# A change to a kernel

A Trainium2 kernel in raw Bass. Each change is traced through the code before it is run; then its result is given, and at the end why.

## The inputs

From the reference program:

~~~python
kernel_name = 'mk_gps_d2_gnn_r8_4cd7da'
~~~

The reference program's inputs, by name, type and shape:

~~~text
x: float32 [1024, 512]
src: int32 [33792]
dst: int32 [33792]
edge_attr_64: float32 [33792, 64]
L0_gnn_Wq: float32 [512, 512]
L0_gnn_bq: float32 [512]
L0_gnn_Wk: float32 [512, 512]
L0_gnn_bk: float32 [512]
L0_gnn_Wv: float32 [512, 512]
L0_gnn_bv: float32 [512]
L0_mix_w_qkv: float32 [512, 1536]
L0_mix_w_out: float32 [512, 512]
L0_mix_b_out: float32 [512]
L0_ffn_switch_w: float32 [16, 512]
L0_ffn_switch_b: float32 [16]
L0_ffn_expert_w: float32 [16, 512, 512]
L0_ffn_expert_b: float32 [16, 512]
L1_gnn_u: float32 [1, 16]
L1_gnn_W1: float32 [576, 1024]
L1_gnn_b1: float32 [1024]
L1_gnn_W2: float32 [1024, 512]
L1_gnn_b2: float32 [512]
L1_mix_base_centers: float32 [8, 16, 64]
L1_mix_center_deltas: float32 [8, 16, 64]
L1_mix_log_scales: float32 [8, 16]
L1_mix_log_amps: float32 [8, 16]
L1_mix_movement_scale_param: float32 [1]
L1_mix_temperature: float32 [1]
L1_mix_qkv_w: float32 [1536, 512]
L1_mix_out_w: float32 [512, 512]
L1_ffn_router_w: float32 [64, 512]
L1_ffn_w1: float32 [256, 512]
L1_ffn_b1: float32 [256]
L1_ffn_w2: float32 [512, 256]
L1_ffn_b2: float32 [512]
~~~

## The kernel

This version passes the check below. Parts that the changes do not touch are left out, as marked.

~~~python
from contextlib import ExitStack
import numpy as np
import concourse.bass as bass
from concourse import mybir
F32 = mybir.dt.float32
F32R = mybir.dt.float32r
I32 = mybir.dt.int32
BF16 = mybir.dt.bfloat16
U32 = mybir.dt.uint32
U16 = mybir.dt.uint16
ALU = mybir.AluOpType
ACT = mybir.ActivationFunctionType
AX = mybir.AxisListType.X
P = 128
N = 1024
D = 512
T = N // P
C = D // P
HALF = N // 2
TH = T // 2
EDGES = 33792
EK = 8
CHUNK = P * EK
NCH = EDGES // CHUNK
EA = 64
SCATTERS = EDGES // P
BATCH = 12
EXPERTS = 16
CAP = int(1.2 * N / EXPERTS)
SLOTS = EXPERTS * CAP
WRING = 6
E2 = 64
CAP2 = 512
HID = 1024
FFN = 256
HEADS = 8
PAIRS = HEADS // 2
HD = D // HEADS
SPLATS = 16
KROWS = 3 * SPLATS
MROWS = KROWS + 2
EPS = 1e-5
NEG = -1000000.0
BIG = 3.0e38
ATT_SCALE = float(1.0 / np.sqrt(np.float32(D)))
MIX_SCALE = 1.0 / float(np.sqrt(HD)) / N
K_ID, K_TRI, K_IOTA, K_ONE = 0, 128, 256, 384
K_TOK, K_REV16, K_REV64, K_LOQ, K_LOK, K_LO8, K_CUP, K_CDN, K_NHI = 512, 520, 536, 600, 601, 602, 610, 643, 676
K_COLS = 684
# ... lines 50 to 65 left out
    return t
def plan_jobs():
    jobs = []
    turn = [0]
    def add(*name, bank=None):
        if bank is None:
            bank = turn[0] % 8
            turn[0] += 1
        jobs.append((name, bank))
    add("span", bank=7)
    add("spanT", bank=7)
    for t in range(T):
        add("xT", 0, t, bank=t % 4)
    for m in range(C):
        add("G", m, bank=4 + m)
    for m in range(C):
        add("GK", m)
    add("VK")
    for m in range(C):
        add("M", m)
    for m in range(C):
        add("B", m)
    add("U")
    add("R")
    for m in range(C):
# ... lines 91 to 99 left out
    for it in range(T):
# ... lines 101 to 191 left out
WEIGHTS = [("mWk", 1, None), ("mWv", 3, None), ("mWo", 1, ("GK", 3)), ("mWqT", 3, ("VK",)),
# ... lines 193 to 196 left out
ROW_LOADS = [(0, 2), (2, 8), (8, 16)]
GROUPS = [((0, 2), (2, 4), (4, 6), (6, 8)), ((0, 4), (4, 7), (7, 8)), ((0, 4), (4, 8)), ((0, 4), (4, 7), (7, 8))]
def build(nc, a):
# ... lines 200 to 209 left out
    for name, _, _ in WEIGHTS:
        stage_of[name] = {"W1a": 2, "W2a": 3}.get(name, (loads[0] + loads[1]) % 2)
        place_of[name] = loads[stage_of[name]]
        loads[stage_of[name]] += 1
    last_staged = {name: max([i for i, (o, _, _) in enumerate(WEIGHTS[:windex[name]]) if stage_of[o] == stage_of[name]],
                             default=None) for name in windex}
    with ExitStack() as ctx:
        def sb(name, shape, dt=F32):
            return ctx.enter_context(nc.sbuf_tensor(name, shape, dt))
        def f32(ap):
            return ap[:].bitcast(F32)
        def sem(name):
            return ctx.enter_context(nc.semaphore(name))
        xn = sb("xn", [P, T, D])
        arena = sb("arena", [P, NCH * EK * (EA + 1)])
        wraw = sb("wraw", [P, 2, C * D])
        slot = [sb(f"slot{i}", [P, 2, C, D], F32R) for i in range(4)]
        xT = [sb(f"xT{i}", [P, 2, C, HALF], F32R) for i in range(2)]
        kst = sb("kst", [P, K_COLS])
        dstf = sb("dstf", [P, NCH, EK])
        key = sb("key", [P, SCATTERS], U32)
        rowa = sb("rowa", [P, D])
        rowb = sb("rowb", [P, D])
        agg = sb("agg", [P, T, EA])
        cols = sb("cols", [P, 176])
        keyring = sb("keyring", [P, 2, BATCH], U32)
        zero16 = sb("zero16", [P, 1], U16)
        spans = sb("spans", [P, 2, NCH])
        plan = sb("plan", [1, 2, T], I32)
        idx = sb("idx", [P, 2, T], U32)
        bank = ctx.enter_context(nc.psum_tensor("bank", [P, 8, 512], F32))
        iota = kst[:, K_IOTA:K_IOTA + P]
        ident = kst[:, K_ID:K_ID + P]
        tri = kst[:, K_TRI:K_TRI + P]
        ones = kst[:, K_ONE:K_ONE + P]
        zero_row = kst[0:1, K_TRI:K_TRI + 1].bitcast(BF16)[:, 0:1].to_broadcast([1, P])
        one_row = kst[0:1, K_ONE:K_ONE + 2 * P].bitcast(BF16)
        edges = arena[:, :].rearrange("p (c k d) -> p c k d", k=EK, d=EA + 1)
        AW = T * D
        xres = arena[:, 0:AW].rearrange("p (t d) -> p t d", t=T)
        scores = arena[:, AW:3 * AW].rearrange("p (t j) -> p t j", t=T)
        nadj = arena[:, 3 * AW:4 * AW].bitcast(U16).rearrange("p (t j) -> p t j", t=T)
        ering = arena[:, AW:AW + WRING * C * D].rearrange("p (w c d) -> p w c d", w=WRING, c=C)
        gath = arena[:, AW:2 * AW].rearrange("p (t d) -> p t d", t=T)
        aggT = arena[0:EA + 1, 2 * AW:2 * AW + N]
        w1e = arena[0:EA + 1, 2 * AW + N:2 * AW + 2 * N]
        vone = arena[:, AW:AW + T * HEADS * (HD + 1)].rearrange("p (t h m) -> p t h m", t=T, h=HEADS)
        otmp = arena[0:HD + 1, 3 * AW - 2 * N:3 * AW].rearrange("p (r i) -> p r i", r=2)
        pring = arena[:, 3 * AW:4 * AW].rearrange("p (r i) -> p r i", r=4)
        tail = arena[:, 4 * AW:4 * AW + 6 * P].rearrange("p (r t e) -> p r t e", r=6, t=T)
        big6 = arena[:, AW:AW + 8 * D].rearrange("p (r t e) -> p r t e", r=8, t=T)
        onehot = xn[:, 0:2, :].rearrange("p k (t n) -> p k t n", n=P)
        ecopy = xn[:, 2:4, :][:, :, 0:4 * (EA + 1)].rearrange("p k (t d) -> p k t d", t=4)
# ... lines 263 to 296 left out
        def dram(name, shape, dt=F32):
            return nc.dram_tensor(name, shape, dt, kind="Internal").ap()
        adjd = dram("not_adjacent", (N * N, 1), U16)
        xbuf = dram("expert_rows", (SLOTS + N, D))
# ... lines 301 to 305 left out
        w_in = [sem(f"w_in{i}") for i in range(4)]
        w_hi = sem("w_hi")
        w_split = sem("w_split")
        x_in = [sem(f"x_in{i}") for i in range(4)]
        const_in = sem("const_in")
        ids_in = sem("ids_in")
        rows_in = sem("rows_in")
        small_in = sem("small_in")
        edges_in = [sem(f"edges_in{i}") for i in range(3)]
        fills = sem("fills")
        adj_cleared = sem("adj_cleared")
        buf_cleared = sem("buf_cleared")
        keys_ready = sem("keys_ready")
        dst_ready = sem("dst_ready")
        key_copied = sem("key_copied")
        batch_ready = sem("batch_ready")
        scattered = [sem(f"scattered{i}") for i in range(2)]
        adj_in = sem("adj_in")
        xres_in = sem("xres_in")
        span_done = sem("span_done")
        plan_ready = sem("plan_ready")
        onehots = sem("onehots")
        edges_copied = sem("edges_copied")
# ... lines 329 to 368 left out
        def finished(eng, *name):
            eng.wait_ge(mm_done, index[name] + 1)
        def emptied(eng, *name):
            eng.wait_ge(evicted[bank_of[name]], turn_of[name] + 1)
        def group_number(layer, g):
            return sum(len(x) for x in GROUPS[:layer]) + g
        def at(*name):
            return bank[:, bank_of[name], :]
        def hl(buf, *where):
            return (buf[(slice(None), 0, *where)], buf[(slice(None), 1, *where)])
        hi_order = {}
        def hi_number(name):
            return hi_order[name]
# ... lines 382 to 391 left out
        def turned(t):
            return hl(xT[t // TH], slice(None), slice(t % TH * P, t % TH * P + P))
        def bankcols(name, t=None):
            return at(*name).rearrange("p (c s) -> p c s", c=C)
# ... lines 396 to 421 left out
        def _(sp):
# ... lines 423 to 444 left out
            }
            def load_weight(name):
                raw, arrived = staging[stage_of[name]], w_in[stage_of[name]]
                dst = raw.rearrange("p (c n) -> p c n", c=C)
                if last_staged[name] is not None:
                    sp.wait_ge(w_split, last_staged[name] + 1)
                if name == "F":
                    sp.dma_start(raw[:, 0:C * FFN].rearrange("p (c n) -> p c n", c=C),
                                 a["w1T"].rearrange("(c p) n -> p c n", p=P)).then_inc(arrived, 16)
                    sp.dma_start(raw[:, C * FFN:2 * C * FFN].rearrange("p (c n) -> p c n", c=2),
                                 a["w2T"].rearrange("(c p) n -> p c n", p=P)).then_inc(arrived, 16)
                else:
                    sp.dma_start(dst, wsrc[name]).then_inc(arrived, 16)
            load_weight("mWk")
            sp.wait_ge(dst_ready, 1)
            sp.wait_ge(keys_ready, 1)
            load_weight("mWv")
            sp.wait_ge(fills, 2)
            sp.dma_start(adjd.rearrange("(p a j) b -> p a (j b)", p=P, a=T),
                         agg[:, :, :].rearrange("p t e -> p (t e)").bitcast(U16).unsqueeze(1)
                         .to_broadcast([P, T, N])).then_inc(adj_cleared, 16)
            sp.dma_start(xbuf[0:SLOTS].rearrange("(p e) d -> p e d", p=CAP),
                         rowb[0:CAP, :].unsqueeze(1).to_broadcast([CAP, EXPERTS, D])).then_inc(buf_cleared, 16)
            for name, dst in (("bq_col", bqc), ("bk_col", bkc)):
                sp.dma_start(dst, a[name]).then_inc(small_in, 16)
            sp.dma_start(swT[:, :, :], a["swT"].rearrange("(c p) e -> p c e", p=P)).then_inc(small_in, 16)
            sp.dma_start(sbrow[:, :], a["L0_ffn_switch_b"].rearrange("(a e) -> a e", a=1)
                         .to_broadcast([P, EXPERTS])).then_inc(small_in, 16)
            sp.dma_start(f1c, a["ffn_b1_col"]).then_inc(small_in, 16)
            sp.dma_start(rowa[:, :], a["L0_gnn_bv"].rearrange("(a d) -> a d", a=1).to_broadcast([P, D])).then_inc(rows_in, 16)
            sp.wait_ge(buf_cleared, 16)
            sp.dma_start(rowb[:, :], a["L0_mix_b_out"].rearrange("(a d) -> a d", a=1).to_broadcast([P, D])).then_inc(rows_in, 16)
            ev = a["edge_attr_64"].rearrange("(c p k) d -> p c k d", p=P, k=EK)
            third = NCH // 3
            for i in range(3):
                for c in range(i * third, (i + 1) * third):
                    sp.dma_start(edges[:, c, :, 0:EA], ev[:, c]).then_inc(edges_in[i], 16)
            for name in ("mWo", "mWqT", "WqT", "WkT", "Wv"):
                load_weight(name)
            for n in range(T):
                emptied(sp, "seg", n)
            sp.dma_start(xres, a["x"].rearrange("(t p) d -> p t d", p=P)).then_inc(xres_in, 16)
            for i in range(2):
                sp.wait_ge(scattered[i], 16 * SCATTERS // 2)
            sp.dma_start(nadj, adjd.rearrange("(t p j) b -> p t (j b)", p=P, t=T)).then_inc(adj_in, 16)
            def load_expert(e):
                if e >= WRING:
                    finished(sp, "eY", e - WRING)
                sp.dma_start(ering[:, e % WRING], a["ewT"][e].rearrange("(c p) f -> p c f", p=P)).then_inc(ew_in[e % WRING], 16)
            def load_rows(group):
                lo, hi = ROW_LOADS[group]
                rows = f32(slot[2 + lo // 8])[0:CAP, :, :, :].rearrange("p v c d -> p (v c) d")[:, lo % 8:lo % 8 + hi - lo, :]
                sp.dma_start(rows, xbuf[lo * CAP:hi * CAP].rearrange("(e p) d -> p e d", p=CAP)).then_inc(xb_in[group], 16)
            def load_bias(e):
                if e >= 4:
                    emptied(sp, "eY", e - 4)
                sp.dma_start(eb[e % 4], a["L0_ffn_expert_b"][e:e + 1].to_broadcast([CAP, D])).then_inc(eb_in[e % 4], 16)
            sp.wait_ge(p_ready, T)
            for t in range(T):
# ... lines 504 to 526 left out
            sp.dma_start(ctr[:, 0:2, :, :], a["splat_ctr"]).then_inc(par_in, 16)
            sp.dma_start(par[:, 8, 0:1], a["L1_mix_movement_scale_param"].rearrange("(a b) -> a b", a=1).to_broadcast([P, 1])).then_inc(par_in, 16)
            sp.dma_start(par[:, 8, 1:2], a["L1_mix_temperature"].rearrange("(a b) -> a b", a=1).to_broadcast([P, 1])).then_inc(par_in, 16)
            sp.wait_ge(bias_added, 1)
            sp.dma_start(rowa[:, :], a["L1_gnn_b2"].rearrange("(a d) -> a d", a=1).to_broadcast([P, D])).then_inc(rowa_in, 16)
            sp.dma_start(rowb[:, :], a["L1_ffn_b2"].rearrange("(a d) -> a d", a=1).to_broadcast([P, D])).then_inc(rowb_in, 16)
            sp.wait_ge(res_ready, 2 * T)
            sp.dma_start(w1e[0:EA], a["L1_gnn_W1"][D:D + EA]).then_inc(w1e_in, 16)
            sp.dma_start(w1e[EA:EA + 1], a["L1_gnn_b1"].rearrange("(a n) -> a n", a=1)).then_inc(w1e_in, 16)
            for name in ("W1b", "W2b", "Lq", "Lk", "Lv", "Lo"):
                load_weight(name)
            for c in range(PAIRS):
# ... lines 539 to 549 left out
                if c == 0:
                    load_weight("F")
            sp.wait_ge(w_split, len(WEIGHTS))
            sp.dma_start(rwT, a["rwT"].rearrange("(c p) e -> p c e", p=P)).then_inc(rw_in, 16)
            ov = a["out"].rearrange("(t p) d -> t p d", p=P)
            for t in range(T):
                sp.wait_ge(y_ready, t + 1)
                sp.dma_start(ov[t], xres[:, t, :]).then_inc(out_sent, 16)
            sp.wait_ge(out_sent, 16 * T)
        @blk.gpsimd
        def _(pool):
            pool.memset(zero16[:, :], 0).then_inc(fills, 1)
            pool.wait_ge(fills, 3)
            pool.wait_ge(adj_cleared, 16)
            pool.wait_ge(keys_ready, 1)
            def scatter_half(i, h):
                pool.tensor_copy(keyring[:, h, :], key[:, bass.ds(i * (2 * BATCH) + h * BATCH, BATCH)]).then_inc(key_copied, 1)
                pool.wait_ge(key_copied, i * 2 + (h + 1))
                pool.sem_inc(batch_ready, 1)
                for b in range(BATCH):
                    pool.indirect_dma_start(adjd, bass.IndirectOffsetOnAxis(ap=keyring[:, h, b:b + 1], axis=0),
                                            zero16[:, :], None).then_inc(scattered[h], 16)
            for h in range(2):
                scatter_half(0, h)
            with pool.Fori(1, SCATTERS // (2 * BATCH)) as i:
                for h in range(2):
                    pool.wait_ge(scattered[h], i * (16 * BATCH))
                    scatter_half(i, h)
            pool.wait_ge(buf_cleared, 16)
            pool.wait_ge(route_ready, 1)
            for t in range(T):
                pool.wait_ge(xn_ready, T + t + 1)
                pool.indirect_dma_start(xbuf, bass.IndirectOffsetOnAxis(ap=idx[:, 0, t:t + 1], axis=0),
                                        xn[:, t, :], None).then_inc(rows_sent, 16)
            pool.wait_ge(route_ready, 2)
            pool.wait_ge(y_out[0], 16 * EXPERTS // 2)
            pool.wait_ge(y_out[1], 16 * EXPERTS // 2)
            finished(pool, "eY", EXPERTS - 1)
            for t in range(T):
                pool.indirect_dma_start(gath[:, t, :], None, ybuf,
                                        bass.IndirectOffsetOnAxis(ap=idx[:, 1, t:t + 1], axis=0)).then_inc(gathered[t], 16)
            pool.wait_ge(rowa_in, 16)
            for t in range(T):
                pool.wait_ge(xn_ready, 2 * T + t + 1)
                pool.tensor_tensor(xres[:, t, :], xres[:, t, :], xn[:, t, :], ALU.add).then_inc(rows_added, 1)
            for t in range(T):
                pool.wait_ge(rows_added, t + 1)
                pool.tensor_tensor(xres[:, t, :], xres[:, t, :], rowa[:, :], ALU.add).then_inc(rows_added, 1)
        @blk.tensor
        def _(pe):
            def open_bank(*name):
                if turn_of[name]:
                    pe.wait_ge(evicted[bank_of[name]], turn_of[name])
                return at(*name)
            def close(ins):
                ins.then_inc(mm_done, 1)
            def mm3(out, L, R, start, stop, **kw):
                pe.matmul(out, L[1], R[0], start=start, stop=False, **kw)
                pe.matmul(out, L[0], R[0], start=False, stop=False, **kw)
                return pe.matmul(out, L[0], R[1], start=False, stop=stop, **kw)
            def turn_rows(layer, t):
                pe.wait_ge(xn_ready, layer * T + t + 1)
                o = open_bank("xT", layer, t)
                for c in range(C):
                    ins = pe.transpose(o[:, c * P:(c + 1) * P], xn[:, t, c * P:(c + 1) * P], ident)
                close(ins)
            def xt(t, c):
                return hl(xT[t // TH], c, slice(t % TH * P, t % TH * P + P))
            def sl(s, c, lo=0, hi=D):
                return hl(slot[s], c, slice(lo, hi))
            def product(name, L, R, ks=C, waits=None):
                o = open_bank(*name)
                for k in range(ks):
                    if waits:
                        waits(k)
                    ins = mm3(o, L(k), R(k), k == 0, k == ks - 1)
                close(ins)
            def chunk(c):
                return slice(c * P, (c + 1) * P)
            def router_logits(n, w):
                e = (EXPERTS, E2)[n]
                pe.wait_ge(router_split, n + 1)
                for th in range(2):
                    for t in range(th * TH, (th + 1) * TH):
                        emptied(pe, "xT", 2 * n + 1, t)
                    o = open_bank("lT", n, th)
                    for k in range(C):
                        ins = mm3(o[0:e, :], hl(w, k), hl(xT[th], k), k == 0, k == C - 1)
                    close(ins)
                name = "rt%d" % n
                o = open_bank(name)
                for t in range(T):
                    if t % TH == 0:
                        emptied(pe, "lT", n, t // TH)
                    ins = pe.transpose(o[:, t * e:(t + 1) * e], lT[n][:, chunk(t)], ident[0:e, 0:e])
                close(ins)
            pe.wait_ge(const_in, 16)
            pe.wait_ge(span_done, 1)
            o = open_bank("span")
            close(pe.transpose(o[0:2 * NCH, 0:P], spans[:, :, :].rearrange("p a c -> p (a c)"), ident))
            emptied(pe, "span")
            o = open_bank("spanT")
            close(pe.transpose(o[0:1, 0:2 * NCH], cols[0:2 * NCH, 172:173], ident[0:2 * NCH, 0:2 * NCH]))
            for t in range(T):
                turn_rows(0, t)
                for m in range(C):
                    if t == 0:
                        open_bank("G", m)
                    ins = pe.matmul(at("G", m), xn[:, t, chunk(m)], xn[:, t, :], start=t == 0, stop=t == T - 1)
                    if t == T - 1:
                        close(ins)
            for m in range(C):
                if m == 0:
                    pe.wait_ge(w_split, windex["mWk"] + 1)
                    for k in range(C):
                        emptied(pe, "G", k)
                product(("GK", m), lambda k: sl(0, k, m * P, m * P + P), lambda k: sl(1, k))
            pe.wait_ge(w_split, windex["mWv"] + 1)
            o = open_bank("VK")
            for p in range(C):
                for k in range(C):
# ... lines 671 to 673 left out
            close(ins)
            pe.wait_ge(w_split, windex["mWo"] + 1)
            emptied(pe, "VK")
            for p in range(C):
                product(("M", p), lambda k: sl(0, 0, p * P, p * P + P), lambda k: sl(1, p), ks=1)
            pe.wait_ge(w_split, windex["mWqT"] + 1)
            for p in range(C):
                emptied(pe, "M", p)
            for m in range(C):
                product(("B", m), lambda k: sl(3, k, m * P, m * P + P), lambda k: sl(2, k))
            pe.wait_ge(w_split, windex["WkT"] + 1)
            pe.wait_ge(small_in, 80)
            o = open_bank("U")
# ... lines 687 to 702 left out
                product(("A", m), lambda k: sl(0, k, m * P, m * P + P), lambda k: sl(2, k))
            for m in range(C):
                emptied(pe, "A", m)
            for t in range(T):
                emptied(pe, "xT", 0, t)
            for th in range(2):
                for c in range(C):
                    product(("Q", c, th), lambda k: sl(3, k, c * P, c * P + P), lambda k: hl(xT[th], k))
            for i in range(3):
                pe.wait_ge(edges_in[i], 16 * (NCH // 3))
            pe.wait_ge(plan_ready, 1)
            for k in range(2):
                pe.nop().then_inc(halves, 1)
            count = pe.alloc_register("pe_half_chunks")
            pe.reg_mov(count, 0)
            for n in range(T + 1):
                if n < T:
                    o = open_bank("seg", n)[0:EA + 1, 0:P]
                    pe.matmul(o, zero_row[:, 0:EA + 1], one_row[:, 0:P], start=True, stop=False)
                    first = pe.value_load(plan[0:1, 0, n:n + 1], min_val=0, max_val=NCH - 1)
                    end = pe.value_load(plan[0:1, 1, n:n + 1], min_val=1, max_val=NCH)
                    with pe.Fori(first, end) as c:
                        done = pe.snap(count, min_val=0, max_val=2 * T * NCH)
                        for k in range(2):
                            pe.wait_ge(onehots, done + (k + 1))
                            pe.wait_ge(edges_copied, done + (k + 1))
                            for j in range(4):
                                ins = pe.matmul(o, ecopy[:, k, j, :], onehot[:, k, j, :], start=False, stop=False)
# ... lines 731 to 740 left out
            for it in range(T):
                for jh in range(2):
                    product(("S", it, jh), lambda k: hl(slot[2 * (it // TH)], k, slice(it % TH * P, it % TH * P + P)),
                            lambda k: hl(xT[jh], k))
            pe.wait_ge(w_split, windex["Wv"] + 1)
            for t in range(T):
                product(("V", t), lambda k: xt(t, k), lambda k: sl(3, k))
# ... lines 748 to 829 left out
            for n, side in enumerate("qk"):
                pe.wait_ge(w_split, windex[("Lq", "Lk")[n]] + 1)
                for c in range(PAIRS + 1):
# ... lines 833 to 835 left out
                    if c > 0:
# ... lines 837 to 839 left out
                        for th in range(2):
# ... lines 841 to 843 left out
                            close(pe.matmul(o, cblk[:, c - 1, :], qsq[:, g % 2, 0, w], start=False, stop=True))
            def stack(s, c, rows, lo, hi):
                v = slot[s][:, :, :, :].rearrange("p a (b x) d -> p (a b) (x d)", x=2)
                return v[rows, c, lo:hi]
            def krows(h, n):
                return slice(64 * (h % 2), 64 * (h % 2) + n)
            def two(o, lhsT, s, c, rows):
                for jh in range(2):
                    ins = pe.matmul(bank[:, o + jh, :], lhsT, stack(s, c, rows, jh * HALF, (jh + 1) * HALF), start=True, stop=True)
                return ins
# ... lines 854 to 927 left out
        def send_y(act, e):
            emptied(act, "eY", e)
            act.dma_start(ybuf[e * CAP:(e + 1) * CAP], ey[e % 2]).then_inc(y_out[e % 2], 16)
        def vk_at(s, v, rows, cs):
            return s[rows, v, 0, :].rearrange("p (c e) -> p c e", c=C)[:, :, cs]
        @blk.scalar
        def _(act):
            steps = [0]
            def link(ins):
                steps[0] += 1
                ins.then_inc(achain, 1)
                act.wait_ge(achain, steps[0])
            def split_weight(name):
                i = windex[name]
                _, s, after = WEIGHTS[i]
                act.wait_ge(w_in[stage_of[name]], 16 * (place_of[name] + (2 if name == "F" else 1)))
                if after:
                    finished(act, *after)
                act.activation(slot[s][:, 0, :, :].rearrange("p c d -> p (c d)"), staging[stage_of[name]], ACT.Copy).then_inc(w_hi, 1)
            def hi(name, **kw):
                (h, _), src = target(name)
                finished(act, *name)
                act.activation(h, src, kw.pop("func", ACT.Copy), **kw).then_inc(hi_done, 1)
            def deviation(layer, g):
                w = slice(*GROUPS[layer][g])
                act.wait_ge(var_ready, group_number(layer, g) + 1)
                act.activation(rstd[:, w], rstd[:, w], ACT.Sqrt).then_inc(std_ready, 1)
# ... lines 955 to 980 left out
            emptied(act, "U")
            for th in range(2):
                for c in range(C):
                    hi(("Q", c, th), func=ACT.Identity, bias=ucol[:, c:c + 1])
            split_weight("Wv")
            act.wait_ge(small_in, 80)
            act.activation(swP[:, 0], swT[:, :, :], ACT.Copy).then_inc(router_hi, 1)
            emptied(act, "R")
            for i in range(3):
                act.wait_ge(edges_in[i], 16 * (NCH // 3))
            act.wait_ge(plan_ready, 1)
            count = act.alloc_register("act_half_chunks")
            act.reg_mov(count, 0)
            for n in range(T):
                first = act.value_load(plan[0:1, 0, n:n + 1], min_val=0, max_val=NCH - 1)
                end = act.value_load(plan[0:1, 1, n:n + 1], min_val=1, max_val=NCH)
                with act.Fori(first, end) as c:
                    done = act.snap(count, min_val=0, max_val=2 * T * NCH)
                    for k in range(2):
                        act.wait_ge(halves, done + (k + 1))
                        part = edges[:, bass.ds(c, 1), 4 * k:4 * k + 4, :].rearrange("p c k d -> p (c k) d")
                        act.activation(ecopy[:, k, :, :], part, ACT.Copy).then_inc(edges_copied, 1)
                    act.reg_add(count, count, 2)
            for n in range(T):
                emptied(act, "seg", n)
            for it in range(T):
                for jh in range(2):
                    finished(act, "S", it, jh)
                    act.activation(scores[:, it, jh * HALF:(jh + 1) * HALF], at("S", it, jh), ACT.Identity,
                                   bias=rcol[:, it:it + 1], scale=ATT_SCALE).then_inc(evicted[bank_of[("S", it, jh)]], 1)
            for t in range(T):
# ... lines 1012 to 1029 left out
            for th in range(2):
                finished(act, "lT", 0, th)
                act.activation(lT[0][:, th * HALF:(th + 1) * HALF], at("lT", 0, th)[0:EXPERTS, :], ACT.Copy).then_inc(evicted[bank_of[("lT", 0, th)]], 1)
            act.wait_ge(logit_ready, 1)
            act.activation(tail[:, 1], tail[:, 1], ACT.Exp).then_inc(lexp_done, 1)
            for e in range(EXPERTS):
                finished(act, "eT", e)
                if e >= 2:
                    finished(act, "eY", e - 2)
                act.activation(xbT[e % 2], at("eT", e)[:, 0:C * CAP].rearrange("p (c s) -> p c s", c=C), ACT.Copy).then_inc(evicted[bank_of[("eT", e)]], 1)
                if e >= 1:
                    send_y(act, e - 1)
# ... lines 1042 to 1092 left out
            for step in attention_steps():
# ... lines 1094 to 1105 left out
                if step[0] == "O" and step[2] == T - 1:
                    h = step[1]
                    finished(act, "O", h)
                    if h >= 2:
                        finished(act, "oU", h - 2)
                    act.activation(otmp[:, h % 2, :], bank[0:HD + 1, 6:8, :].rearrange("p a i -> p (a i)"), ACT.Copy).then_inc(evicted[6], 1)
                if step[0] == "oT":
                    finished(act, *step)
# ... lines 1114 to 1120 left out
            act.wait_ge(rw_in, 16)
            act.activation(rwP[:, 0], rwT, ACT.Copy).then_inc(router_hi, 1)
            for t in range(T):
                hi(("xT", 3, t))
            for th in range(2):
                finished(act, "lT", 1, th)
                act.activation(lT[1][:, th * HALF:(th + 1) * HALF], at("lT", 1, th)[0:E2, :], ACT.Copy).then_inc(evicted[bank_of[("lT", 1, th)]], 1)
            act.wait_ge(logit_ready, 2)
            act.activation(big6[:, 1], big6[:, 1], ACT.Exp).then_inc(lexp_done, 1)
# ... lines 1130 to 1135 left out
        def _(dve):
            steps = [0]
            def link(ins):
                steps[0] += 1
                ins.then_inc(chain, 1)
                dve.wait_ge(chain, steps[0])
            def split_weight(name):
                i = windex[name]
                s = WEIGHTS[i][1]
                dve.wait_ge(w_hi, i + 1)
                flat = slot[s][:, :, :, :].rearrange("p v c d -> p v (c d)")
                dve.tensor_tensor(flat[:, 1], staging[stage_of[name]], f32(flat[:, 0]), ALU.subtract).then_inc(w_split, 1)
            def lo(name, bias=None, op=ALU.add):
                (h, l), src = target(name)
                dve.wait_ge(hi_done, hi_number(name) + 1)
                if bias is None:
                    ins = dve.tensor_tensor(l, src, f32(h), ALU.subtract)
                else:
                    ins = dve.scalar_tensor_tensor(l, src, bias, f32(h), op, ALU.subtract)
                ins.then_inc(evicted[bank_of[name]], 1)
            def moments(t, src):
                link(dve.bn_stats(stat[:, t, :], src))
                return dve.bn_aggr(mv[:, t, :], stat[:, t, :])
            def variance(layer, g):
                w = slice(*GROUPS[layer][g])
                dve.tensor_scalar(rstd[:, w], mv[:, w, 1], EPS, None, ALU.add).then_inc(var_ready, 1)
            def normalise(layer, g, src):
                w = slice(*GROUPS[layer][g])
                dve.wait_ge(std_ready, group_number(layer, g) + 1)
                link(dve.reciprocal(rstd[:, w], rstd[:, w]))
                for t in range(*GROUPS[layer][g]):
                    dve.tensor_scalar(xn[:, t, :], src(t), mv[:, t, 0:1], rstd[:, t:t + 1], ALU.subtract, ALU.mult).then_inc(xn_ready, 1)
            dve.memset(agg[:, :, :].rearrange("p t e -> p (t e)").bitcast(U16), 1).then_inc(fills, 1)
            dve.memset(rowb[:, :], 0.0).then_inc(fills, 1)
            link(dve.memset(edges[:, :, :, EA:EA + 1], 1.0))
            dve.wait_ge(ids_in, 48)
            dve.scalar_tensor_tensor(key[:, :], srci, float(N), dsti, ALU.mult, ALU.add).then_inc(keys_ready, 1)
            dve.tensor_copy(dstf[:, :, :].rearrange("p c k -> p (c k)"), dstc).then_inc(dst_ready, 1)
            dve.wait_ge(dst_ready, 1)
            link(dve.tensor_reduce(spans[:, 0, :], dstf[:, :, :], AX, ALU.min))
            link(dve.tensor_reduce(spans[:, 1, :], dstf[:, :, :], AX, ALU.max))
            dve.tensor_scalar(spans[:, 0, :], spans[:, 0, :], -1.0, None, ALU.mult).then_inc(span_done, 1)
            for t in range(T):
                dve.wait_ge(x_in[t // 2], 16)
                link(moments(t, xn[:, t, :]))
                if t % 2:
                    variance(0, t // 2)
                    if t > 2:
                        normalise(0, t // 2 - 1, lambda t: xn[:, t, :])
            normalise(0, 3, lambda t: xn[:, t, :])
            finished(dve, "span")
            dve.tensor_reduce(cols[0:2 * NCH, 172:173], at("span")[0:2 * NCH, 0:P], AX, ALU.max).then_inc(evicted[bank_of[("span",)]], 1)
            finished(dve, "spanT")
            scratch = slot[2][0:1, :, :, :].rearrange("p v c d -> p (v c d)")
            span = scratch[:, 0:2 * NCH]
            dve.tensor_copy(span, at("spanT")[0:1, 0:2 * NCH]).then_inc(evicted[bank_of[("spanT",)]], 1)
            for t in range(T):
                lo(("xT", 0, t))
            emptied(dve, "spanT")
            near = [scratch[:, 128 + 512 * i:128 + 512 * i + T * NCH].rearrange("p (n c) -> p n c", c=NCH) for i in range(3)]
            got = [scratch[:, 2048 + 32 * i:2048 + 32 * i + T] for i in range(4)]
            def over_n(ap):
                return ap.unsqueeze(1).to_broadcast([1, T, NCH])
            def over_c(col):
                return kst[0:1, col:col + T].unsqueeze(2).to_broadcast([1, T, NCH])
            link(dve.tensor_tensor(near[0], over_n(f32(span[:, NCH:2 * NCH])), over_c(K_LO8), ALU.is_ge))
            link(dve.tensor_tensor(near[1], over_n(f32(span[:, 0:NCH])), over_c(K_NHI), ALU.is_ge))
            link(dve.tensor_tensor(near[2], f32(near[0]), f32(near[1]), ALU.mult))
            link(dve.tensor_tensor(near[0], f32(near[2]), over_n(kst[0:1, K_CUP:K_CUP + NCH]), ALU.mult))
# ... lines 1205 to 1236 left out
            finished(dve, "U")
            dve.tensor_copy(cols[:, 136:141], at("U")[:, 0:C + 1]).then_inc(evicted[bank_of[("U",)]], 1)
            emptied(dve, "U")
            finished(dve, "R")
            dve.wait_ge(adj_cleared, 16)
            for t in range(T):
                ins = dve.tensor_tensor_reduce(wdump, xn[:, t, :], at("R"), 1.0, 0.0, ALU.mult, ALU.add, rcol[:, t:t + 1])
# ... lines 1244 to 1247 left out
            for th in range(2):
                for c in range(C):
                    lo(("Q", c, th), bias=ucol[:, c:c + 1])
            split_weight("Wv")
            dve.wait_ge(router_hi, 1)
            dve.tensor_tensor(swP[:, 1], swT[:, :, :], f32(swP[:, 0]), ALU.subtract).then_inc(router_split, 1)
            def mean_features(n):
                finished(dve, "segT", n)
                o, c = at("segT", n), tmpc[:, n % 2:n % 2 + 1]
                link(dve.tensor_scalar(c, o[:, EA:EA + 1], 1.0, None, ALU.max))
                link(dve.reciprocal(c, c))
                dve.tensor_scalar(agg[:, n, :], o[:, 0:EA], c, None, ALU.mult).then_inc(evicted[bank_of[("segT", n)]], 1)
            count = dve.alloc_register("dve_half_chunks")
            dve.reg_mov(count, 0)
            dve.wait_ge(plan_ready, 1)
            for n in range(T):
                if n:
                    link(dve.tensor_scalar(dstf[:, :, :], dstf[:, :, :], float(-P), None, ALU.add))
                first = dve.value_load(plan[0:1, 0, n:n + 1], min_val=0, max_val=NCH - 1)
                end = dve.value_load(plan[0:1, 1, n:n + 1], min_val=1, max_val=NCH)
                with dve.Fori(first, end) as c:
                    done = dve.snap(count, min_val=0, max_val=2 * T * NCH)
                    for k in range(2):
                        dve.wait_ge(halves, done + (k + 1))
                        ids = dstf[:, bass.ds(c, 1), 4 * k:4 * k + 4].rearrange("p c k -> p (c k)")
                        dve.tensor_tensor(onehot[:, k, :, :], ids.unsqueeze(2).to_broadcast([P, 4, P]),
                                          iota.unsqueeze(1).to_broadcast([P, 4, P]), ALU.is_equal).then_inc(onehots, 1)
                    dve.reg_add(count, count, 2)
                finished(dve, "seg", n)
                if n >= 2:
                    finished(dve, "segT", n - 2)
                dve.tensor_copy(seg[:, n % 2, :], at("seg", n)[0:EA + 1, 0:P]).then_inc(evicted[bank_of[("seg", n)]], 1)
                if n > 0:
                    mean_features(n - 1)
# ... lines 1282 to 1293 left out
            def mask(t):
                for jh in range(2):
                    emptied(dve, "S", t, jh)
                link(dve.copy_predicated(scores[:, t, :], nadj[:, t, :], tmpc[:, 0:1].to_broadcast([P, N])))
                link(dve.tensor_reduce(c_c[:, t:t + 1], scores[:, t, :], AX, ALU.max))
                dve.tensor_scalar(c_a[:, t:t + 1], c_c[:, t:t + 1], -1.0, None, ALU.mult).then_inc(masked, 1)
# ... lines 1300 to 1324 left out
            def before(Z, tot, cum, n):
                for t in range(1, T):
                    ins = dve.tensor_tensor(Z[:, t, :], tot[:, t - 1, :], Z[:, t - 1, :], ALU.add)
                    if t < T - 1:
                        link(ins)
                ins.then_inc(evicted[bank_of[("tot" + n,)]], 1)
                emptied(dve, "tot" + n)
                dve.tensor_tensor(Z, cum, Z, ALU.add).then_inc(evicted[bank_of[("cum" + n,)]], 1)
                emptied(dve, "cum" + n)
            L, X, OH, Y = tail[:, 0], tail[:, 1], tail[:, 2], tail[:, 3]
            def over_e(ap, e):
                return ap.unsqueeze(2).to_broadcast([P, T, e])
            def over_t(lo_, e):
                return kst[:, lo_:lo_ + e].unsqueeze(1).to_broadcast([P, T, e])
            dve.tensor_tensor(L, at("rt0")[:, 0:P].rearrange("p (t e) -> p t e", t=T),
                              sbrow[:, :].unsqueeze(1).to_broadcast([P, T, EXPERTS]), ALU.add).then_inc(evicted[bank_of[("rt0",)]], 1)
            emptied(dve, "rt0")
            link(dve.tensor_reduce(c_a, L, AX, ALU.max))
# ... lines 1343 to 1354 left out
            Z = tail[:, 4]
# ... lines 1356 to 1374 left out
            for e in range(EXPERTS):
                finished(dve, "eY", e)
                dve.wait_ge(eb_in[e % 4], 16 * (e // 4 + 1))
                if e >= 2:
                    dve.wait_ge(y_out[e % 2], 16 * (e // 2))
                dve.tensor_tensor(ey[e % 2], at("eY", e)[0:CAP, :], eb[e % 4], ALU.add).then_inc(evicted[bank_of[("eY", e)]], 1)
                if e in (6, 8):
                    split_weight("W1a" if e == 6 else "W2a")
            for g in range(2):
                finished(dve, "aggT", g)
                dve.tensor_copy(aggT[0:EA, g * HALF:(g + 1) * HALF], at("aggT", g)[0:EA, :]).then_inc(evicted[bank_of[("aggT", g)]], 1)
            dve.memset(aggT[EA:EA + 1, :], 1.0).then_inc(blk_ready, 1)
            dve.wait_ge(res_ready, T)
            dve.wait_ge(rows_sent, 16 * T)
# ... lines 1389 to 1478 left out
            for step in attention_steps():
                if step[0] == "L":
# ... lines 1481 to 1485 left out
                    dve.tensor_reduce(mx[:, h // 2 % 2, h % 2, it:it + 1], bank[:, b:b + 2, :].rearrange("p a i -> p (a i)"),
                                      AX, ALU.max).then_inc(evicted[b], 1)
                elif step[0] == "V1":
                    t = step[1]
# ... lines 1490 to 1528 left out
            def first_of(oh, logits, greatest):
                link(dve.tensor_tensor(oh, logits, over_e(greatest, E2), ALU.is_equal))
                link(dve.tensor_tensor(Y, oh, over_t(K_REV64, E2), ALU.mult))
                link(dve.tensor_reduce(c_b, Y, AX, ALU.max))
                link(dve.tensor_tensor(oh, Y, over_e(c_b, E2), ALU.is_equal))
# ... lines 1534 to 1567 left out
SHAPES = [("x", (N, D), F32), ("src_scatter", (P, SCATTERS), I32), ("dst_scatter", (P, SCATTERS), I32),
# ... lines 1569 to 1579 left out
def kernel(**inputs):
# ... lines 1581 to 1583 left out
    def turn(name):
        return np.swapaxes(given[name], -1, -2)
# ... lines 1586 to 1614 left out
    for name, shape, dt in SHAPES:
        arrays["in_" + name] = np.ascontiguousarray(laid[name])
        aps[name] = nc.dram_tensor("in_" + name, shape, dt, kind="ExternalInput").ap()
    aps["out"] = nc.dram_tensor("out_x", (N, D), F32, kind="ExternalOutput").ap()
# ... lines 1619 to 1622 left out
~~~

## The check

Each version is built for the chip and then run in the instruction-level simulator with its race detector on. The run must end, and the outputs must be finite and agree with the reference within bounds. A version can fail by a data race, a semaphore race, a deadlock, NaN or inf, wrong values, a read of memory that it has not written, or a refusal by the build. The simulator fills memory that was never written with NaN and refuses most reads of bytes that still belong to an earlier tile.

## Change 1, to the kernel above

~~~diff
--- before.py
+++ after.py
@@ -72,12 +72,12 @@
             bank = turn[0] % 8
             turn[0] += 1
         jobs.append((name, bank))
-    add("span", bank=7)
-    add("spanT", bank=7)
     for t in range(T):
         add("xT", 0, t, bank=t % 4)
     for m in range(C):
         add("G", m, bank=4 + m)
+    add("span", bank=0)
+    add("spanT", bank=1)
     for m in range(C):
         add("GK", m)
     add("VK")
@@ -221,7 +221,7 @@
         def sem(name):
             return ctx.enter_context(nc.semaphore(name))
         xn = sb("xn", [P, T, D])
-        arena = sb("arena", [P, NCH * EK * (EA + 1)])
+        arena = sb("arena", [P, max(NCH * EK * EA, 4 * T * D + 6 * P)])
         wraw = sb("wraw", [P, 2, C * D])
         slot = [sb(f"slot{i}", [P, 2, C, D], F32R) for i in range(4)]
         xT = [sb(f"xT{i}", [P, 2, C, HALF], F32R) for i in range(2)]
@@ -244,7 +244,7 @@
         ones = kst[:, K_ONE:K_ONE + P]
         zero_row = kst[0:1, K_TRI:K_TRI + 1].bitcast(BF16)[:, 0:1].to_broadcast([1, P])
         one_row = kst[0:1, K_ONE:K_ONE + 2 * P].bitcast(BF16)
-        edges = arena[:, :].rearrange("p (c k d) -> p c k d", k=EK, d=EA + 1)
+        edges = arena[:, 0:NCH * EK * EA].rearrange("p (c k d) -> p c k d", k=EK, d=EA)
         AW = T * D
         xres = arena[:, 0:AW].rearrange("p (t d) -> p t d", t=T)
         scores = arena[:, AW:3 * AW].rearrange("p (t j) -> p t j", t=T)
@@ -312,7 +312,9 @@
         rows_in = sem("rows_in")
         small_in = sem("small_in")
         edges_in = [sem(f"edges_in{i}") for i in range(3)]
-        fills = sem("fills")
+        fill_ready = sem("fill_ready")
+        zero_ready = sem("zero_ready")
+        ones_ready = sem("ones_ready")
         adj_cleared = sem("adj_cleared")
         buf_cleared = sem("buf_cleared")
         keys_ready = sem("keys_ready")
@@ -456,31 +458,37 @@
                 else:
                     sp.dma_start(dst, wsrc[name]).then_inc(arrived, 16)
             load_weight("mWk")
+            sp.wait_ge(fill_ready, 2)
+            sp.dma_start(adjd.rearrange("(p a j) b -> p a (j b)", p=P, a=T),
+                         agg[:, :, :].rearrange("p t e -> p (t e)").bitcast(U16).unsqueeze(1)
+                         .to_broadcast([P, T, N])).then_inc(adj_cleared, 16)
             sp.wait_ge(dst_ready, 1)
             sp.wait_ge(keys_ready, 1)
             load_weight("mWv")
-            sp.wait_ge(fills, 2)
-            sp.dma_start(adjd.rearrange("(p a j) b -> p a (j b)", p=P, a=T),
-                         agg[:, :, :].rearrange("p t e -> p (t e)").bitcast(U16).unsqueeze(1)
-                         .to_broadcast([P, T, N])).then_inc(adj_cleared, 16)
-            sp.dma_start(xbuf[0:SLOTS].rearrange("(p e) d -> p e d", p=CAP),
-                         rowb[0:CAP, :].unsqueeze(1).to_broadcast([CAP, EXPERTS, D])).then_inc(buf_cleared, 16)
+            ev = a["edge_attr_64"].rearrange("(c p k) d -> p c (k d)", p=P, k=EK)
+            third = NCH // 3
+            def load_edges(i):
+                w = slice(i * third, (i + 1) * third)
+                sp.dma_start(edges[:, w].rearrange("p c k d -> p c (k d)"), ev[:, w]).then_inc(edges_in[i], 16)
+            load_edges(0)
+            load_weight("mWo")
             for name, dst in (("bq_col", bqc), ("bk_col", bkc)):
                 sp.dma_start(dst, a[name]).then_inc(small_in, 16)
             sp.dma_start(swT[:, :, :], a["swT"].rearrange("(c p) e -> p c e", p=P)).then_inc(small_in, 16)
             sp.dma_start(sbrow[:, :], a["L0_ffn_switch_b"].rearrange("(a e) -> a e", a=1)
                          .to_broadcast([P, EXPERTS])).then_inc(small_in, 16)
             sp.dma_start(f1c, a["ffn_b1_col"]).then_inc(small_in, 16)
+            load_weight("mWqT")
+            load_weight("WqT")
+            load_weight("WkT")
+            load_edges(1)
+            load_edges(2)
             sp.dma_start(rowa[:, :], a["L0_gnn_bv"].rearrange("(a d) -> a d", a=1).to_broadcast([P, D])).then_inc(rows_in, 16)
+            sp.dma_start(xbuf[0:SLOTS].rearrange("(p e) d -> p e d", p=CAP),
+                         rowb[0:CAP, :].unsqueeze(1).to_broadcast([CAP, EXPERTS, D])).then_inc(buf_cleared, 16)
             sp.wait_ge(buf_cleared, 16)
             sp.dma_start(rowb[:, :], a["L0_mix_b_out"].rearrange("(a d) -> a d", a=1).to_broadcast([P, D])).then_inc(rows_in, 16)
-            ev = a["edge_attr_64"].rearrange("(c p k) d -> p c k d", p=P, k=EK)
-            third = NCH // 3
-            for i in range(3):
-                for c in range(i * third, (i + 1) * third):
-                    sp.dma_start(edges[:, c, :, 0:EA], ev[:, c]).then_inc(edges_in[i], 16)
-            for name in ("mWo", "mWqT", "WqT", "WkT", "Wv"):
-                load_weight(name)
+            load_weight("Wv")
             for n in range(T):
                 emptied(sp, "seg", n)
             sp.dma_start(xres, a["x"].rearrange("(t p) d -> p t d", p=P)).then_inc(xres_in, 16)
@@ -558,8 +566,8 @@
             sp.wait_ge(out_sent, 16 * T)
         @blk.gpsimd
         def _(pool):
-            pool.memset(zero16[:, :], 0).then_inc(fills, 1)
-            pool.wait_ge(fills, 3)
+            pool.memset(zero16[:, :], 0).then_inc(zero_ready, 1)
+            pool.wait_ge(zero_ready, 1)
             pool.wait_ge(adj_cleared, 16)
             pool.wait_ge(keys_ready, 1)
             def scatter_half(i, h):
@@ -644,12 +652,6 @@
                     ins = pe.transpose(o[:, t * e:(t + 1) * e], lT[n][:, chunk(t)], ident[0:e, 0:e])
                 close(ins)
             pe.wait_ge(const_in, 16)
-            pe.wait_ge(span_done, 1)
-            o = open_bank("span")
-            close(pe.transpose(o[0:2 * NCH, 0:P], spans[:, :, :].rearrange("p a c -> p (a c)"), ident))
-            emptied(pe, "span")
-            o = open_bank("spanT")
-            close(pe.transpose(o[0:1, 0:2 * NCH], cols[0:2 * NCH, 172:173], ident[0:2 * NCH, 0:2 * NCH]))
             for t in range(T):
                 turn_rows(0, t)
                 for m in range(C):
@@ -658,6 +660,12 @@
                     ins = pe.matmul(at("G", m), xn[:, t, chunk(m)], xn[:, t, :], start=t == 0, stop=t == T - 1)
                     if t == T - 1:
                         close(ins)
+            pe.wait_ge(span_done, 1)
+            o = open_bank("span")
+            close(pe.transpose(o[0:2 * NCH, 0:P], spans[:, :, :].rearrange("p a c -> p (a c)"), ident))
+            emptied(pe, "span")
+            o = open_bank("spanT")
+            close(pe.transpose(o[0:1, 0:2 * NCH], cols[0:2 * NCH, 172:173], ident[0:2 * NCH, 0:2 * NCH]))
             for m in range(C):
                 if m == 0:
                     pe.wait_ge(w_split, windex["mWk"] + 1)
@@ -709,8 +717,9 @@
                 for c in range(C):
                     product(("Q", c, th), lambda k: sl(3, k, c * P, c * P + P), lambda k: hl(xT[th], k))
             for i in range(3):
-                pe.wait_ge(edges_in[i], 16 * (NCH // 3))
+                pe.wait_ge(edges_in[i], 16)
             pe.wait_ge(plan_ready, 1)
+            pe.wait_ge(ones_ready, 1)
             for k in range(2):
                 pe.nop().then_inc(halves, 1)
             count = pe.alloc_register("pe_half_chunks")
@@ -987,7 +996,7 @@
             act.activation(swP[:, 0], swT[:, :, :], ACT.Copy).then_inc(router_hi, 1)
             emptied(act, "R")
             for i in range(3):
-                act.wait_ge(edges_in[i], 16 * (NCH // 3))
+                act.wait_ge(edges_in[i], 16)
             act.wait_ge(plan_ready, 1)
             count = act.alloc_register("act_half_chunks")
             act.reg_mov(count, 0)
@@ -999,7 +1008,7 @@
                     for k in range(2):
                         act.wait_ge(halves, done + (k + 1))
                         part = edges[:, bass.ds(c, 1), 4 * k:4 * k + 4, :].rearrange("p c k d -> p (c k) d")
-                        act.activation(ecopy[:, k, :, :], part, ACT.Copy).then_inc(edges_copied, 1)
+                        act.activation(ecopy[:, k, :, 0:EA], part, ACT.Copy).then_inc(edges_copied, 1)
                     act.reg_add(count, count, 2)
             for n in range(T):
                 emptied(act, "seg", n)
@@ -1165,9 +1174,8 @@
                 link(dve.reciprocal(rstd[:, w], rstd[:, w]))
                 for t in range(*GROUPS[layer][g]):
                     dve.tensor_scalar(xn[:, t, :], src(t), mv[:, t, 0:1], rstd[:, t:t + 1], ALU.subtract, ALU.mult).then_inc(xn_ready, 1)
-            dve.memset(agg[:, :, :].rearrange("p t e -> p (t e)").bitcast(U16), 1).then_inc(fills, 1)
-            dve.memset(rowb[:, :], 0.0).then_inc(fills, 1)
-            link(dve.memset(edges[:, :, :, EA:EA + 1], 1.0))
+            dve.memset(agg[:, :, :].rearrange("p t e -> p (t e)").bitcast(U16), 1).then_inc(fill_ready, 1)
+            dve.memset(rowb[:, :], 0.0).then_inc(fill_ready, 1)
             dve.wait_ge(ids_in, 48)
             dve.scalar_tensor_tensor(key[:, :], srci, float(N), dsti, ALU.mult, ALU.add).then_inc(keys_ready, 1)
             dve.tensor_copy(dstf[:, :, :].rearrange("p c k -> p (c k)"), dstc).then_inc(dst_ready, 1)
@@ -1183,14 +1191,14 @@
                     if t > 2:
                         normalise(0, t // 2 - 1, lambda t: xn[:, t, :])
             normalise(0, 3, lambda t: xn[:, t, :])
+            for t in range(T):
+                lo(("xT", 0, t))
             finished(dve, "span")
             dve.tensor_reduce(cols[0:2 * NCH, 172:173], at("span")[0:2 * NCH, 0:P], AX, ALU.max).then_inc(evicted[bank_of[("span",)]], 1)
             finished(dve, "spanT")
             scratch = slot[2][0:1, :, :, :].rearrange("p v c d -> p (v c d)")
             span = scratch[:, 0:2 * NCH]
             dve.tensor_copy(span, at("spanT")[0:1, 0:2 * NCH]).then_inc(evicted[bank_of[("spanT",)]], 1)
-            for t in range(T):
-                lo(("xT", 0, t))
             emptied(dve, "spanT")
             near = [scratch[:, 128 + 512 * i:128 + 512 * i + T * NCH].rearrange("p (n c) -> p n c", c=NCH) for i in range(3)]
             got = [scratch[:, 2048 + 32 * i:2048 + 32 * i + T] for i in range(4)]
@@ -1257,6 +1265,7 @@
                 link(dve.tensor_scalar(c, o[:, EA:EA + 1], 1.0, None, ALU.max))
                 link(dve.reciprocal(c, c))
                 dve.tensor_scalar(agg[:, n, :], o[:, 0:EA], c, None, ALU.mult).then_inc(evicted[bank_of[("segT", n)]], 1)
+            dve.memset(ecopy[:, :, :, EA:EA + 1], 1.0).then_inc(ones_ready, 1)
             count = dve.alloc_register("dve_half_chunks")
             dve.reg_mov(count, 0)
             dve.wait_ge(plan_ready, 1)
~~~

### Trace

**Step 1. Hunks in order.**
- `plan_jobs`: "span" and "spanT" move behind the xT and G jobs, from bank 7 to banks 0 and 1.
- `arena` becomes max(NCH\*EK\*EA, 4\*T\*D+6\*P); `edges` loses its ones column.
- `fills` splits into `fill_ready`, `zero_ready` and `ones_ready`.
- SP: the adjd clear moves forward. Edges become three DMAs between weight loads. The rowa, rowb and xbuf DMAs move behind WkT.
- Pool waits for `zero_ready` instead of `fills` 3.
- PE: the span transposes move behind G; edge waits become 16; a `ones_ready` wait is new.
- ACT: edge waits become 16; the copy writes `ecopy[:, k, :, 0:EA]`.
- DVE: the fills are renamed and the edges memset goes. `lo(("xT",0,t))` moves ahead of the span work. A memset of the `ecopy` ones column is new.

**Step 2. Does `mm_done` order still match the jobs?**
Jobs: xT 0..7 take indices 0..7, G 0..3 take 8..11, span 12, spanT 13, GK from 14. PE closes xT 0..6 at trips 0..6. At t=7 it closes xT 7 inside `turn_rows`, then G 0..3, then span and spanT. These orders match, so `finished(dve, "span")` waits for 13, the thirteenth close.

**Step 3. Bank turns.**
Bank 0 now holds xT 0, xT 4, span, then GK 0 (automatic banks start at 0, since an explicit bank does not advance `turn`). Turns are 0, 1, 2, 3. Bank 1 holds xT 1, xT 5, spanT, GK 1. `open_bank("span")` waits for evicted[0] ≥ 2, which `lo` of xT 4 gives. `emptied(pe,"span")` waits for 3, from the DVE reduce. `open_bank("spanT")` waits for evicted[1] ≥ 2, given by xT 5. GK 0 and GK 1 each wait for 3. G on banks 4..7 now has turn 0, so G 3 needs no wait on bank 7, which is unused before it.
Could evictions come out of job order? DVE does all eight `lo` calls, then the span reduce, then the spanT copy, all on one engine. Order holds.

**Step 4. Does the move create a cycle?**
DVE normalises every tile before `lo`, so `xn_ready` reaches 8 without PE. PE at xT 4 waits for evicted[0] ≥ 1, which DVE `lo` of xT 0 gives after ACT's `hi`. ACT's `hi` waits for `finished` only. Had the `lo` loop stayed behind `finished(dve,"span")`, PE at xT 4 would have stuck; the diff moves it in front. `span_done` is incremented before the moments. `cols[...172:173]` is read by PE behind `emptied(pe,"span")`. No cycle in the printed lines; ACT lines 955 to 980 are left out.

**Step 5. PSUM collisions on banks 0 and 1.**
The span transpose writes bank 0. ACT's read of xT 4 there is finished, because `lo` waited for `hi_done` before it increments `evicted`. While DVE reduces bank 0, PE waits in `emptied(pe,"span")`. The Trainium skill page on PSUM asks for ordering by bank, and it is present.

**Step 6. scratch in slot 2.**
DVE still uses `slot[2]` for the plan. B reads `sl(2, k)`, the M product. M needs `w_split` for mWo, which DVE supplies. Where DVE splits relative to the plan is in lines 1205 to 1236, left out; M is also behind GK, which is behind `emptied` of spanT.

**Step 7. Arena.**
33\*8\*64 = 16896; 16384+768 = 17152; the maximum is 17152 against 17160 before. `tail` ends at exactly 17152. Edges end at 16896, so `tail` rows 4 and 5 no longer receive edge data.
Is one of them read before it is written? `Z = tail[:, 4]` needs `Z[:, 0, :]` in `before`. Its setting is in left-out lines; the earlier version would have summed edge attributes there if nothing set it, giving wrong counts. A write must therefore exist.

**Step 8. Edge DMAs.**
NCH=33, third=11. `(c p k) d -> p c (k d)` merges k (step 64) with d (step 1): runs of 512 elements. Both sides are [128, 11, 512]. Each semaphore gets 16 from one DMA, and waits are 16. About 88 descriptors per engine, far below 65,535. The removed memset no longer needs ordering against these writes.

**Step 9. SP order and deadlock.**
The adjd clear waits for `fill_ready` 2, both from DVE's first two instructions. This also ends the old case where Pool's increment could stand in for rowb. The load of mWo waits for `w_split` 1, that of WkT for the split of mWqT. The small loads (five, 80 in all) now come after `w_split` 1, and the printed waits for 80 come at U and later. `load_edges(1)` and `(2)` follow WkT's issue; edge consumers come after Q. rowa and rowb now follow four splits. Readers of `rows_in` are in left-out lines; rowa holds a GNN bias and rowb an output bias, so nothing printed before WkT needs them. The xbuf clear reads rowb before the overwrite, held by `wait_ge(buf_cleared, 16)`. Pool waits for `buf_cleared` before writing xbuf.
The wait for `dst_ready` and `keys_ready` remains ahead of mWv.

**Step 10. Pool.**
The zero16 memset increments `zero_ready`, and Pool waits for 1 before the scatters. `adj_cleared` and `keys_ready` remain.

**Step 11. Ones column.**
`ecopy` is `xn[:, 2:4]`, first 260 elements of each tile. The memset writes element 64 of each 65, shape [P,2,4,1].
Does it overwrite xn still in use? PE's xn reads (xT, G) precede Q; DVE has passed `lo(("Q", ...))`, which rests on `finished(act, Q)`. The R reduction over xn is earlier in DVE's queue, with semaphore-waited work in between. Same footing as the onehot writes to `xn[:, 0:2]`.
Who orders it before ACT and PE? PE waits for `ones_ready`, then raises `halves`, and ACT writes only after `halves`. Both k halves are set. ACT writes [P,4,64] from [P,4,64], never column 64, so the ones survive every trip, first to last. The matmul reads all 65 columns after `edges_copied`.
Can DVE reach the memset? It needs `router_hi` from ACT, which comes after `split_weight("Wv")`, before ACT's edge waits. No dependence on PE's seg loop.

**Step 12. Weighing.**
No fault emerges. The riskiest new access is the lasting ones column inside xn, closed by `pe.wait_ge(ones_ready, 1)` ahead of `halves`. The bank move is closed by the moved `lo` loop. Remaining doubt lies in left-out readers of `rows_in` and the `tail` rows. The forecast is a pass.

Verdict before the run: it passes the check (chance of passing: 88 in 100).

### Result

The version passed the check.

## Why change 1 passed

A near version failed with a semaphore race:

~~~text
SemaphoreRace: SP (I-62) waits for semaphore $127 fills >= 2, which can be met by Pool (I-257) (incremented it to 1), DVE (I-5687) (incremented it to 2) and also by DVE (I-5687) (incremented it to 2), DVE (I-5688) (incremented it to 3): on hardware the wait may pass after either.
~~~

From that version to this one (the hunks that bear on the fault; 3 others are left out):

~~~diff
--- before.py
+++ after.py
@@ -313,5 +313,7 @@
         small_in = sem("small_in")
         edges_in = [sem(f"edges_in{i}") for i in range(3)]
-        fills = sem("fills")
+        fill_ready = sem("fill_ready")
+        zero_ready = sem("zero_ready")
+        ones_ready = sem("ones_ready")
         adj_cleared = sem("adj_cleared")
         buf_cleared = sem("buf_cleared")
@@ -457,5 +459,5 @@
                     sp.dma_start(dst, wsrc[name]).then_inc(arrived, 16)
             load_weight("mWk")
-            sp.wait_ge(fills, 2)
+            sp.wait_ge(fill_ready, 2)
             sp.dma_start(adjd.rearrange("(p a j) b -> p a (j b)", p=P, a=T),
                          agg[:, :, :].rearrange("p t e -> p (t e)").bitcast(U16).unsqueeze(1)
@@ -565,6 +567,6 @@
         @blk.gpsimd
         def _(pool):
-            pool.memset(zero16[:, :], 0).then_inc(fills, 1)
-            pool.wait_ge(fills, 3)
+            pool.memset(zero16[:, :], 0).then_inc(zero_ready, 1)
+            pool.wait_ge(zero_ready, 1)
             pool.wait_ge(adj_cleared, 16)
             pool.wait_ge(keys_ready, 1)
@@ -1173,6 +1175,6 @@
                 for t in range(*GROUPS[layer][g]):
                     dve.tensor_scalar(xn[:, t, :], src(t), mv[:, t, 0:1], rstd[:, t:t + 1], ALU.subtract, ALU.mult).then_inc(xn_ready, 1)
-            dve.memset(agg[:, :, :].rearrange("p t e -> p (t e)").bitcast(U16), 1).then_inc(fills, 1)
-            dve.memset(rowb[:, :], 0.0).then_inc(fills, 1)
+            dve.memset(agg[:, :, :].rearrange("p t e -> p (t e)").bitcast(U16), 1).then_inc(fill_ready, 1)
+            dve.memset(rowb[:, :], 0.0).then_inc(fill_ready, 1)
             dve.wait_ge(ids_in, 48)
             dve.scalar_tensor_tensor(key[:, :], srci, float(N), dsti, ALU.mult, ALU.add).then_inc(keys_ready, 1)
~~~

The place most easily broken is the clear of `adjd`, which moves ahead of `sp.wait_ge(dst_ready, 1)`. DVE raises `dst_ready` after both its fills. In the earlier passing kernel that wait therefore stood before `sp.wait_ge(fills, 2)`, and the `agg` and `rowb` memsets were already counted whatever Pool had added.

The near version kept `fills` after the move. The message shows `fills >= 2` met by Pool (I-257) plus DVE (I-5687), or with I-5687 and I-5688 both counted. By the code these two are the `agg` and `rowb` memsets. The rule, from the message, is that one wait may not be met by different sets of increments.

The passing version gives SP `sp.wait_ge(fill_ready, 2)`, raised only by those two DVE memsets, and moves Pool's memset to `zero_ready`. A value of 2 now has one meaning.

The near version's race would likely do no harm to data on a chip (not run). Both ways to 2 include the `agg` memset, the only fill the first DMA reads, since the Trainium skill's page on TensorE calls the DVE queue strict FIFO. The `xbuf` clear, which reads `rowb`, comes later, behind `dst_ready`.

The trace in hindsight. The forecast was right. Step 9 decided it: `fill_ready` 2 comes "both from DVE's first two instructions". One claim there is false: "This also ends the old case where Pool's increment could stand in for rowb". In the old kernel `sp.wait_ge(dst_ready, 1)` preceded the wait on `fills`, so both DVE increments were already in. The case arose only in the near version, where the wait moved ahead. Step 10 covers the Pool side. The recounted numbers hold: 17152 and 17160 arena columns, 88 descriptors, 13 for span. Step 7's "A write must therefore exist" was inferred from the earlier pass, since the lines that would show it are left out, as are the `rows_in` readers of step 9. The pass settles both doubts for the simulator only.

To carry over. When a wait on a semaphore raised by several engines moves ahead of another wait, check whether that other wait had fixed which increments were in; if so, give the moved wait a semaphore raised only by the writes it needs.
